# A change to a kernel

A Trainium2 kernel in raw Bass. Each change is traced through the code before it is run; then its result is given, and at the end why.

## The inputs

The reference program's inputs, by name, type and shape:

~~~text
L0_attn_hidden_states: float32 [2, 1024, 256]
L0_attn_Wq: float32 [2048, 256]
L0_attn_Wk: float32 [2048, 256]
L0_attn_Wv: float32 [2048, 256]
L0_attn_conv_q: float32 [2048, 4]
L0_attn_conv_k: float32 [2048, 4]
L0_attn_conv_v: float32 [2048, 4]
L0_attn_A_log: float32 [16]
L0_attn_dt_bias: float32 [2048]
L0_attn_Wsv: float32 [128, 128]
L0_attn_Wb1: float32 [32, 3]
L0_attn_bb1: float32 [32]
L0_attn_Wb2: float32 [1, 32]
L0_attn_bb2: float32 [1]
L0_attn_Wa1: float32 [32, 3]
L0_attn_ba1: float32 [32]
L0_attn_Wa2: float32 [1, 32]
L0_attn_ba2: float32 [1]
L0_attn_Wg1: float32 [128, 256]
L0_attn_Wg2: float32 [2048, 128]
L0_attn_bg2: float32 [2048]
L0_attn_norm_w: float32 [128]
L0_attn_Wo: float32 [256, 2048]
L0_ffn_w1: float32 [704, 256]
L0_ffn_w2: float32 [704, 256]
L0_ffn_w3: float32 [256, 704]
L1_attn_Wq: float32 [2048, 256]
L1_attn_Wk: float32 [512, 256]
L1_attn_Wv: float32 [512, 256]
L1_attn_Wo: float32 [256, 2048]
L1_attn_bo: float32 [256]
L1_ffn_w_gate_up: float32 [2048, 256]
L1_ffn_w_down: float32 [256, 1024]
L2_attn_wq: float32 [256, 256]
L2_attn_bq: float32 [256]
L2_attn_wk: float32 [256, 32]
L2_attn_bk: float32 [32]
L2_attn_wv: float32 [256, 32]
L2_attn_bv: float32 [32]
L2_attn_wo: float32 [256, 256]
L2_attn_bo: float32 [256]
L2_ffn_gate_weight: float32 [16, 256]
L2_ffn_fc_up_blocks_scale: float32 [16, 16, 128]
L2_ffn_fc_up_global_scale: float32 [1]
L2_ffn_fc_down_blocks_scale: float32 [16, 8, 256]
L2_ffn_fc_down_global_scale: float32 [1]
L2_ffn_fc_up_qweights: int32 [16, 256, 128]
L2_ffn_fc_down_qweights: int32 [16, 128, 256]
L3_attn_qkv_w: float32 [6144, 256]
L3_attn_out_w: float32 [256, 2048]
L3_attn_gate_w: float32 [2048, 256]
L3_attn_norm_w: float32 [2048]
L3_ffn_router_w: float32 [8, 256]
L3_ffn_w_gate: float32 [8, 256, 176]
L3_ffn_w_up: float32 [8, 256, 176]
L3_ffn_w_down: float32 [8, 176, 256]
L3_ffn_sw_gate: float32 [256, 704]
L3_ffn_sw_up: float32 [256, 704]
L3_ffn_sw_down: float32 [704, 256]
L3_ffn_shared_gate_w: float32 [256]
~~~

## The kernel

This version passes the check below. Parts that the changes do not touch are left out, as marked.

~~~python
from contextlib import ExitStack
import numpy as np
import concourse.bass as bass
from concourse import mybir
ALU = mybir.AluOpType
ACT = mybir.ActivationFunctionType
F32 = mybir.dt.float32
I32 = mybir.dt.int32
AX = mybir.AxisListType.X
ds = bass.ds
P = 128
B, S, D = 2, 1024, 256
NT = B * S // P
KD = D // P
GRP = 512
# ... lines 16 to 18 left out
class Chain:
    def __init__(self, eng, sem, base):
        self.eng, self.sem, self.base, self.n, self.at = eng, sem, base, 0, {}
    def did(self, instruction, *step):
        instruction.then_inc(self.sem, 1)
        self.n += 1
        self.at[step] = self.n
        return self.n
    def after(self, *step):
        self.need(self.at[step])
    def need(self, step):
        self.eng.wait_ge(self.sem, self.base + step)
    def link(self, instruction):
        self.need(self.did(instruction))
# ... lines 33 to 39 left out
    def sem(name):
        held.append(nc.alloc_semaphore(prefix + name))
        return held[-1]
# ... lines 43 to 47 left out
def load_and_norm(nc, T, ins):
    with ExitStack() as c:
        sb = lambda n, s: c.enter_context(nc.sbuf_tensor("n0" + n, s, F32))
        sem = stage_semaphores(nc, c, "n0")
# ... lines 52 to 60 left out
        with nc.Block() as block:
            @block.sync
            def _(sp):
# ... lines 64 to 68 left out
            def _(dve):
# ... lines 70 to 86 left out
            def _(act):
                def square(g):
                    act.wait_ge(centred, g + 1)
                    for t in range(C):
                        nc.scalar.activation(sq[:, g % 2, t], xn[:, g * C + t], ACT.Square, accum_out=var[:, g, t:t + 1]).then_inc(squared, 1)
# ... lines 92 to 101 left out
            def _(pool):
                nc.gpsimd.memset(T.mhalf[:], -0.5).then_inc(filled, 1)
                nc.gpsimd.memset(T.ones[:], 1.0).then_inc(filled, 1)
# ... lines 105 to 107 left out
                    nc.gpsimd.tensor_tensor(rstd[:, g], var[:, g], T.mhalf[:, 0:1].to_broadcast([P, C]), ALU.pow).then_inc(rstd_ready, 1)
            @block.tensor
            def _(pe):
                pe.wait_ge(ident_loaded, 16)
                for g in range(NG):
                    pe.wait_ge(xn_ready, g + 1)
                    for kd in range(KD):
                        for j in range(C):
                            last = nc.tensor.transpose(banks[:, g, kd, j * P:(j + 1) * P], xn[:, g * C + j, kd * P:(kd + 1) * P], T.ident[:])
                        last.then_inc(turned, 1)
def store_output(nc, T, out):
    with nc.semaphore("stored") as stored, nc.Block() as block:
        @block.sync
        def _(sp):
            sp.dma_start(out.rearrange("(t p) d -> p t d", p=P), T.x[:]).then_inc(stored, 16)
            sp.wait_ge(stored, 16)
H0 = 16
LV = 7
BL = 5
BW = 1 << BL
# ... lines 128 to 135 stand in the diff
def unit(t, off):
    return t - off if 0 <= t - off < NU0 else None
def delta_attention(nc, T, ins):
    with ExitStack() as c:
        sb = lambda n, s: c.enter_context(nc.sbuf_tensor("d_" + n, s, F32))
        sem = stage_semaphores(nc, c, "d_")
        wts = sb("wts", [P, 2, W_END])
        negA, bgh = sb("negA", [P, 2, 1]), sb("bgh", [P, 2, 1])
        wo = sb("wo", [P, 2, D])
        wsv, wg1 = sb("wsv", [P, P]), sb("wg1", [P, KD, P])
        g1T = sb("g1T", [P, B * S])
# ... lines 147 to 153 stand in the diff
        qkv = sb("qkv", [P, 3, 3, GRP])
        sqs = sb("sqs", [P, 7, GRP])
        vtok, tg = sb("vtok", [P, 4, GRP]), sb("tg", [P, 2, GRP])
        stat = sb("stat", [P, GRP])
        st, pw = sb("st", [P, 2, 5, NC]), sb("pw", [P, 3, 5, NC])
        sums = sb("sums", [P, 3, 3, NC])
        eq = sb("eq", [P, 4, NC])
        iu, ik, s3 = sb("iu", [P, 2, NC]), sb("ik", [P, NC]), sb("s3", [P, NC])
        hid, hid2 = sb("hid", [P, NC, 64]), sb("hid2", [P, NC, 64])
        hid3 = sb("hid3", [P, NC, 64])
        ba, bx = sb("ba", [P, NC, 2]), sb("bx", [P, NC])
        be, a1, rb = sb("be", [P, NC]), sb("a1", [P, NC]), sb("rb", [P, NC])
        z, mz, ez, lp = sb("z", [P, GRP]), sb("mz", [P, GRP]), sb("ez", [P, GRP]), sb("lp", [P, GRP])
        kF, kq = sb("kF", [P, 2, GRP]), sb("kq", [P, 2, 2, GRP])
        tot = sb("tot", [P, 2, 2 * GRP])
        MA, MB = sb("MA", [P, LV - BL + 2, GRP]), sb("MB", [P, BL + 2, P])
        TB, TT, Tm = sb("TB", [P, 2, P]), sb("TT", [P, 2, GRP]), sb("Tm", [P, GRP // 2])
        Xs = sb("Xs", [P, GRP // 2])
        khat, R, Dl = sb("khat", [P, GRP]), sb("R", [P, GRP]), sb("Dl", [P, GRP])
# ... lines 173 to 175 left out
        ms, rr = sb("ms", [P, NC]), sb("rr", [P, NC])
        psum = lambda n, s: c.enter_context(nc.psum_tensor("d_" + n, s, F32))
        fr = psum("fr", [P, 4, GRP])
        lpd, xy, ca, co = psum("lpd", [P, GRP]), psum("xy", [P, GRP]), psum("ca", [P, GRP]), psum("co", [P, GRP])
        tot_at = [2 * GRP - (2 * GRP >> lv) for lv in range(LV + 1)]
        const_loaded, consts_set, tail_set = sem("const_loaded"), sem("consts_set"), sem("tail_set")
        loaded = [sem("loaded0"), sem("loaded1")]
        next_loaded, next_summed, next_mm = sem("next_loaded"), sem("next_summed"), sem("next_mm")
        act_steps, pool_steps, dve_steps = sem("act_steps"), sem("pool_steps"), sem("dve_steps")
        proj_k, evac_k, proj_q, tail_q, evac_q, proj_v = sem("proj_k"), sem("evac_k"), sem("proj_q"), sem("tail_q"), sem("evac_q"), sem("proj_v")
        evac_v, early_added, silu, round_k, round_v, round_q = sem("evac_v"), sem("early_added"), sem("silu"), sem("round_k"), sem("round_v"), sem("round_q")
        vt_mm, vh_mm, err_ready, cross_ready, vh_sq, stat_mm = sem("vt_mm"), sem("vh_mm"), sem("err_ready"), sem("cross_ready"), sem("vh_sq"), sem("stat_mm")
        stat_read, sT_mm, st_sums, sums_ready, norms_ready, s3_ready = sem("stat_read"), sem("sT_mm"), sem("st_sums"), sem("sums_ready"), sem("norms_ready"), sem("s3_ready")
        wo_ready, eq_ready, hid_ready, hid_silu, beta_in, a1_ready = sem("wo_ready"), sem("eq_ready"), sem("hid_ready"), sem("hid_silu"), sem("beta_in"), sem("a1_ready")
        beta_exp, rb_ready, al_mm, z_ready, rb_mm, mz_ready = sem("beta_exp"), sem("rb_ready"), sem("al_mm"), sem("z_ready"), sem("rb_mm"), sem("mz_ready")
        ez_ready, sp_ready, w_exp, w_ready, kq1_ready, dg_mm = sem("ez_ready"), sem("sp_ready"), sem("w_exp"), sem("w_ready"), sem("kq1_ready"), sem("dg_mm")
        diag_ready, out_spread, tt5_ready, tt6_ready, kh_mm, s0_ready = sem("diag_ready"), sem("out_spread"), sem("tt5_ready"), sem("tt6_ready"), sem("kh_mm"), sem("s0_ready")
        tg_mm, osq_ready, og_ready, ss_mm, ms_ready, ms_last = sem("tg_mm"), sem("osq_ready"), sem("og_ready"), sem("ss_mm"), sem("ms_ready"), sem("ms_last")
        rr_ready, yo_mm = sem("rr_ready"), sem("yo_mm")
# ... lines 195 to 201 stand in the diff
        scaled_kq = {i: sem(f"scaled_kq_{i}") for i in (1, 3)}
        x_mm = {i: sem(f"x_mm_{i}") for i in (1, 2, 3, 4, 5, 6)}
        xs_ready = {i: sem(f"xs_ready_{i}") for i in (1, 2, 3, 4, 5, 6)}
        y_mm = {i: sem(f"y_mm_{i}") for i in (1, 2, 3, 4, 5)}
        tm_ready = {i: sem(f"tm_ready_{i}") for i in (2, 3, 4)}
        yt_mm = {i: sem(f"yt_mm_{i}") for i in (5, 6)}
        w_mm = {i: sem(f"w_mm_{i}") for i in (0, 1, 2, 3)}
        r_ready = {i: sem(f"r_ready_{i}") for i in (0, 1, 2, 3)}
        dl_mm = {i: sem(f"dl_mm_{i}") for i in (0, 1, 2, 3)}
        dl_ready = {i: sem(f"dl_ready_{i}") for i in (0, 1, 2, 3)}
        s_mm = {i: sem(f"s_mm_{i}") for i in (0, 1, 2, 3)}
        s_ready = {i: sem(f"s_ready_{i}") for i in (0, 1, 2, 3)}
        o_mm = {i: sem(f"o_mm_{i}") for i in (3,)}
        y_read = {i: sem(f"y_read_{i}") for i in (1,)}
        ch_ = lambda k: slice(k * P, (k + 1) * P)
        band = lambda r: slice(r * BW, (r + 1) * BW)
        blk = lambda k, r: slice(k * P + r * BW, k * P + (r + 1) * BW)
        level_pairs = lambda lv: pairs[:, lv * 64:(lv + 1) * 64] if lv < BL else pairs[:, BL * 64 + (lv - BL) * 256:BL * 64 + (lv - BL + 1) * 256]
        head = lambda u: u // 4
# ... lines 221 to 233 left out
        with nc.Block() as block:
            @block.sync
            def _(sp):
# ... lines 237 to 240 left out
                for h in range(1, H0):
                    if h >= 2:
                        last = 4 * (h - 2) + 3
                        sp.wait_ge(tg_mm, last + 1)
                        sp.wait_ge(mz_ready, last + 1)
# ... lines 246 to 251 left out
            def _(pe):
# ... lines 253 to 271 left out
                    return last
                def in_blocks(at_col, left, right, blocks, shift_in, shift_out):
                    for k in range(NC):
                        for r in blocks:
                            i, o = band(r + shift_in), band(r + shift_out)
                            last = nc.tensor.matmul(xy[o, at_col + k * BW:at_col + (k + 1) * BW], left(i, k, r), right(i, k, r), start=True, stop=True,
                                                    tile_position=(i.start, o.start), skip_group_check=True)
                    return last
                Tb = lambda x: lambda i, k, r: TB[i, x, k * BW:(k + 1) * BW]
                Xb = lambda i, k, r: Xs[i, k * BW:(k + 1) * BW]
                eye_b = lambda i, k, r: eye[i, :]
                low_b = lambda lv: lambda i, k, r: MB[i, lv, k * BW:(k + 1) * BW]
                next_b = lambda i, k, r: MA[i, 0, blk(k, r + 1)]
                for t in range(TURNS):
                    if (u := unit(t, 5)) is not None:
                        if u == 0:
                            pe.wait_ge(xs_ready[2], u + 1)
                        in_blocks(P, Xb, Tb(0), range(NB), 0, 0).then_inc(y_mm[2], 1)
                        pe.wait_ge(masked[3], u + 1)
                        pe.wait_ge(scaled_kq[3], u + 1)
# ... lines 292 to 298 stand in the diff
                            last = nc.tensor.matmul(fr[32 * r:32 * r + 32, 3, :], pick[:, e], sqs[:, j] if j < 7 else osq[:], start=(e == 0), stop=(e == 1),
                                                    tile_position=(0, 32 * r), skip_group_check=True)
                        last.then_inc(stat_mm, 1)
                    if (u := unit(t, 5)) is not None:
                        pe.wait_ge(tm_ready[2], u + 1)
                        in_blocks(0, low_b(3), Tb(1), range(NB), 0, 0).then_inc(x_mm[3], 1)
                        pe.wait_ge(masked[4], u + 1)
                        pe.wait_ge(scaled_kF[4], u + 1)
                        products(u, 5).then_inc(p_mm[5], 1)
                        pe.wait_ge(xs_ready[3], u + 1)
                        in_blocks(P, Xb, Tb(0), range(NB), 0, 0).then_inc(y_mm[3], 1)
                    if (u := unit(t, 3)) is not None:
                        pe.wait_ge(stat_read, u + 1)
                        for j in range(NC):
                            last = nc.tensor.transpose(fr[:, 3, ch_(j)], stat[:, ch_(j)], T.ident[:])
                        last.then_inc(sT_mm, 1)
                    if (u := unit(t, 6)) is not None:
                        if u >= NU0 - 1:
                            pe.wait_ge(s_ready[2], u + 1)
# ... lines 318 to 358 left out
                    if (u := unit(t, 6)) is not None:
                        if u >= NU0 - LAG:
                            if u >= NU0 - 4:
                                pe.wait_ge(osq_ready, u + 1)
                            for j in range(NC):
                                last = nc.tensor.matmul(fr[:, 2, j:j + 1], osq[:, ch_(j)], T.ones[:, 0:1], start=True, stop=True)
# ... lines 365 to 439 left out
                    if (u := unit(t, 2)) is not None:
                        if u == 0:
                            pe.wait_ge(const_loaded, 112)
                            for i, bank in enumerate((lpd, xy, ca, co)):
# ... lines 444 to 482 left out
                nc.tensor.matmul(fr[:, 0, 0:3], T.ones[:], T.f0sums[:, F0], start=True, stop=True).then_inc(next_mm, 1)
            @block.scalar
            def _(act):
                ch = Chain(act, act_steps, 0)
                for t in range(TURNS):
                    if (u := unit(t, 4)) is not None:
                        if u >= 2:
                            act.wait_ge(og_ready, u - 1)
                        act.wait_ge(tg_mm, u + 1)
                        nc.scalar.activation(tg[:, u % 2], fr[:, 1, :], ACT.Tanh, bias=bgh[:, head(u) % 2], scale=0.5)
                    if (u := unit(t, 2)) is not None:
                        if u >= 2:
                            act.wait_ge(early_added, n_second(u))
                        if first(u):
                            act.wait_ge(conv_q[2], u + 1)
                        nc.scalar.activation(qkv[:, u % 3], qkv[:, u % 3], ACT.Silu).then_inc(silu, 1)
                    if (u := unit(t, 4)) is not None:
                        act.wait_ge(x_mm[1], u + 1)
                        nc.scalar.activation(Xs[:, 0:P], xy[:, 0:P], ACT.Copy).then_inc(xs_ready[1], 1)
                    if (u := unit(t, 5)) is not None:
# ... lines 503 to 508 stand in the diff
                        act.wait_ge(round_k, u + 1)
                        nc.scalar.activation(sqs[:, 0], qkv[:, u % 3, 1], ACT.Square)
                        act.wait_ge(round_v, u + 1)
                        nc.scalar.activation(sqs[:, 1], qkv[:, u % 3, 2], ACT.Square)
                        act.wait_ge(err_ready, u + 1)
                        ch.did(nc.scalar.activation(sqs[:, 3], sqs[:, 5], ACT.Square), "err_sq", u)
                        act.wait_ge(round_q, u + 1)
                        nc.scalar.activation(sqs[:, 4], qkv[:, u % 3, 0], ACT.Square)
                    if (u := unit(t, 4)) is not None:
                        act.wait_ge(x_mm[2], u + 1)
                        nc.scalar.activation(Xs[:, 0:P], xy[:, 0:P], ACT.Copy).then_inc(xs_ready[2], 1)
                    if (u := unit(t, 5)) is not None:
                        act.wait_ge(dl_mm[2], u + 1)
                        nc.scalar.activation(Dl[:, ch_(2)], ca[:, 0:P], ACT.Copy).then_inc(dl_ready[2], 1)
                    if (u := unit(t, 2)) is not None:
                        ch.after("err_sq", u)
                        nc.scalar.activation(sqs[:, 5], sqs[:, 5], ACT.Abs)
                        act.wait_ge(cross_ready, u + 1)
                        nc.scalar.activation(sqs[:, 2], fr[:, 3, :], ACT.Square).then_inc(vh_sq, 1)
                        if u < 2:
                            act.wait_ge(vt_mm, u + 1)
                        nc.scalar.activation(vtok[:, u % 4], fr[:, 0, :], ACT.Copy)
                    if (u := unit(t, 0)) is not None:
                        if u % 4 == 0:
                            act.wait_ge(*w_loaded(u))
                            nc.scalar.activation(negA[:, head(u) % 2], w_of(u)[:, W_A:W_A + 1], ACT.Exp)
                    if (u := unit(t, 3)) is not None:
                        act.wait_ge(z_ready, u + 1)
                        ch.did(nc.scalar.activation(ez[:], z[:], ACT.Abs, bias=w_of(u)[:, W_DT:W_DT + 1]), "ez_abs", u)
                    if (u := unit(t, 1)) is not None:
                        if u % 4 == 0:
                            nc.scalar.mul(bgh[:, head(u) % 2], w_of(u)[:, W_BG:W_BG + 1], 0.5)
# ... lines 541 to 546 stand in the diff
                            last = nc.scalar.activation(MA[band(r), 2 + u % 2].rearrange("p (c r i) -> p c r i", c=NC, r=NB)[:, :, r], c3(MB[band(r), BL + u % 2]), ACT.Copy)
                        last.then_inc(out_spread, 1)
                        act.wait_ge(x_mm[3], u + 1)
                        nc.scalar.activation(Xs[:, 0:P], xy[:, 0:P], ACT.Copy).then_inc(xs_ready[3], 1)
                    if (u := unit(t, 2)) is not None:
                        if u < 2:
# ... lines 553 to 563 stand in the diff
                    if (u := unit(t, 1)) is not None:
                        if first(u):
                            if u == 0:
                                act.wait_ge(tail_set, 1)
                            if u < 2:
                                act.wait_ge(proj_k, u + 1)
                            nc.scalar.activation(tail[:, u % 2, 1, 0:3], fr[:, 0, GRP - 3:], ACT.Copy)
                    if (u := unit(t, 5)) is not None:
                        act.wait_ge(dl_mm[3], u + 1)
                        nc.scalar.activation(Dl[:, ch_(3)], ca[:, 0:P], ACT.Copy).then_inc(dl_ready[3], 1)
                    if (u := unit(t, 1)) is not None:
                        if u == 2:
                            act.wait_ge(proj_k, u + 1)
                        nc.scalar.activation(qkv[:, u % 3, 1], fr[:, 0, :], ACT.Copy, scale=tap(u, 1, 3)).then_inc(evac_k, 1)
                    if (u := unit(t, 3)) is not None:
                        act.wait_ge(sp_ready, u + 1)
                        nc.scalar.activation(tot[:, u % 2, 0:GRP], lp[:], ACT.Exp, scale=negA[:, head(u) % 2]).then_inc(w_exp, 1)
                    if (u := unit(t, 1)) is not None:
                        if first(u):
                            act.wait_ge(proj_v, u + 1)
# ... lines 584 to 600 left out
                    if (u := unit(t, 2)) is not None:
                        if u == 0:
                            for i, bank in enumerate((lpd, xy, ca, co)):
                                nc.scalar.activation(g1T[:, i * GRP:(i + 1) * GRP], bank[:], ACT.Copy)
                    if (u := unit(t, 5)) is not None:
                        if u >= NU0 - 1:
                            act.wait_ge(o_mm[3], u + 1)
                        nc.scalar.activation(osq[:], co[:], ACT.Square).then_inc(osq_ready, 1)
# ... lines 609 to 621 left out
                            act.wait_ge(proj_q, u + 1)
                        nc.scalar.activation(qkv[:, u % 3, 0], fr[:, 0, :], ACT.Copy, scale=tap(u, 0, 3)).then_inc(evac_q, 1)
                    if (u := unit(t, 4)) is not None:
                        act.wait_ge(kh_mm, u + 1)
                        nc.scalar.activation(khat[:], fr[:, 3, :], ACT.Copy)
                        act.wait_ge(yt_mm[6], u + 1)
                        nc.scalar.activation(odd(TT[0:64, u % 2], 64), mh(xy[0:64, 256:512], 64), ACT.Copy, scale=-1.0).then_inc(tt6_ready, 1)
                        act.wait_ge(dl_mm[0], u + 1)
                        nc.scalar.activation(Dl[:, ch_(0)], ca[:, 0:P], ACT.Copy).then_inc(dl_ready[0], 1)
                    if (u := unit(t, 1)) is not None:
                        if first(u):
                            nc.scalar.activation(tail[:, u % 2, 0, 0:3], fr[:, 0, GRP - 3:], ACT.Copy).then_inc(tail_q, 1)
                    if (u := unit(t, 2)) is not None:
                        act.wait_ge(hid_ready, u + 1)
                        nc.scalar.activation(hid[:], hid[:], ACT.Silu).then_inc(hid_silu, 1)
            @block.gpsimd
            def _(pool):
                ch = Chain(pool, pool_steps, 0)
                ch.link(nc.gpsimd.memset(pick[:], 0.0))
# ... lines 641 to 651 stand in the diff
                    v = kq[:, u % 2].rearrange("p x (m two h) -> p x m two h", two=2, h=h)[:, :, :, 1]
                    return nc.gpsimd.tensor_tensor(v, v, bc(bc(by_pair(u, lv)[:, :, 0], 2, h), 1, 2), ALU.mult)
                def scale_kF(u, lv):
                    f = even(kF[:, u % 2], 1 << lv)
                    return nc.gpsimd.tensor_tensor(f, f, bc(by_pair(u, lv)[:, :, 1], 2, 1 << lv), ALU.mult)
                def scale_tot(u, lv):
                    t_l = by_pair(u, lv)
                    t_n = tot[:, u % 2, tot_at[lv + 1]:tot_at[lv + 1] + (GRP >> lv) // 2]
                    return nc.gpsimd.tensor_tensor(t_n, t_l[:, :, 0], t_l[:, :, 1], ALU.mult)
                for t in range(TURNS):
                    if (u := unit(t, 3)) is not None:
                        pool.wait_ge(p_mm[1], u + 1)
                        scale_kF(u, 1)
                        scale_kq(u, 1).then_inc(scaled_kq[1], 1)
                        pool.wait_ge(p_mm[2], u + 1)
                        scale_kq(u, 2)
                        scale_kF(u, 2).then_inc(scaled_kF[2], 1)
                        pool.wait_ge(p_mm[3], u + 1)
                        scale_kF(u, 3)
                        scale_kq(u, 3).then_inc(scaled_kq[3], 1)
                        ch.did(scale_tot(u, 3), "scaled_tot[3]", u)
                        ch.after("scaled_tot[3]", u)
                        ch.did(scale_tot(u, 4), "scaled_tot[4]", u)
# ... lines 675 to 677 left out
                        ch.after("scaled_tot[4]", u)
                        ch.did(scale_tot(u, 5), "scaled_tot[5]", u)
                    if (u := unit(t, 4)) is not None:
                        nc.gpsimd.tensor_scalar(eq[:, u % 4], sums[:, u % 3, 0], 1e-5, 1e-11, ALU.mult, ALU.add).then_inc(eq_ready, 1)
                    if (u := unit(t, 3)) is not None:
                        ch.after("scaled_tot[5]", u)
# ... lines 684 to 691 left out
                    if (u := unit(t, 1)) is not None:
# ... lines 693 to 696 left out
                        ch.did(nc.gpsimd.tensor_tensor(pw[:, u % 3], st[:, u % 2], bc(half[:].to_broadcast([P, 5]), 2, NC), ALU.pow), "roots", u)
                        pool.wait_ge(sums_ready, u + 1)
                        nc.gpsimd.tensor_tensor(hid2[:], bc(sums[:, u % 3, 1], 2, 64), bc(mlp[:, 1], 1, NC), ALU.mult)
                        ch.after("roots", u)
                        ch.did(nc.gpsimd.tensor_tensor(hid[:], bc(pw[:, u % 3, 3], 2, 64), bc(mlp[:, 0], 1, NC), ALU.mult), "hid_0", u)
# ... lines 702 to 704 left out
                    if (u := unit(t, 1)) is not None:
                        ch.did(nc.gpsimd.tensor_tensor(iu[:, 0], pw[:, u % 3, 1], pw[:, u % 3, 2], ALU.mult), "norms_mul", u)
# ... lines 707 to 709 left out
                    if (u := unit(t, 1)) is not None:
                        ch.after("hid_0", u)
                        ch.did(nc.gpsimd.tensor_tensor(hid[:], hid[:], hid2[:], ALU.add), "hid_1", u)
                        ch.after("norms_mul", u)
# ... lines 714 to 716 left out
                    if (u := unit(t, 2)) is not None:
                        ch.did(scale_tot(u, 0), "scaled_tot[0]", u)
# ... lines 719 to 725 left out
                    if (u := unit(t, 2)) is not None:
                        ch.after("scaled_tot[0]", u)
                        ch.did(scale_tot(u, 1), "scaled_tot[1]", u)
                    if (u := unit(t, 1)) is not None:
                        if u == 0:
                            ch.after("hid_1", u)
                        nc.gpsimd.tensor_tensor(hid[:], hid[:], bc(mlp[:, 3], 1, NC), ALU.add)
                        pool.wait_ge(s3_ready, u + 1)
                        ch.did(nc.gpsimd.tensor_tensor(hid2[:], bc(s3[:], 2, 64), bc(mlp[:, 2], 1, NC), ALU.mult), "hid_2m", u)
# ... lines 735 to 737 left out
                    if (u := unit(t, 1)) is not None:
                        ch.after("hid_2m", u)
                        nc.gpsimd.tensor_tensor(hid[:], hid[:], hid2[:], ALU.add).then_inc(hid_ready, 1)
                    if (u := unit(t, 2)) is not None:
                        if u >= NU0 - 1:
                            ch.after("scaled_tot[1]", u)
                        scale_tot(u, 2)
                        pool.wait_ge(dg_mm, u + 1)
                        scale_kF(u, 0).then_inc(scaled_kF[0], 1)
            @block.vector
            def _(dve):
                ch = Chain(dve, dve_steps, 0)
                nc.vector.memset(tail[:], 0.0).then_inc(tail_set, 1)
                dve.wait_ge(tail_set, 1)
                def convolve(u, x, i):
                    into = qkv[:, u % 3, x, 3 - i:]
                    return nc.vector.scalar_tensor_tensor(into, fr[:, x // 2, 0:GRP - 3 + i], tap(u, x, i), into, ALU.mult, ALU.add)
                def mask(u, lv):
                    h = 1 << lv
                    t, a, o, n = (MB, lv, BL, 64) if lv < BL else (MA, lv - BL, 2, 256)
# ... lines 758 to 770 stand in the diff
                            nc.vector.tensor_tensor(early[:, :, :, 1], tail[:, u % 2, :, 1:4], bc(taps(u)[:, :, 1], 2, 3), ALU.mult)
                    if (u := unit(t, 3)) is not None:
                        if u >= 3:
                            dve.wait_ge(eq_ready, u - 2)
                        sv = fr[:, 3, :].rearrange("p (c r x) -> p r c x", c=NC, r=4)
                        nc.vector.tensor_copy(sums[:, u % 3], sv[:, 0:3, :, 1]).then_inc(sums_ready, 1)
                    if (u := unit(t, 2)) is not None:
# ... lines 778 to 785 stand in the diff
                        ch.after("tb_ready[4]", u)
                        nc.vector.transpose(TB[:, 1], TB[:, 0]).then_inc(tm_ready[4], 1)
                    if (u := unit(t, 4)) is not None:
                        dve.wait_ge(w_exp, u + 1)
                        nc.vector.tensor_scalar(tot[:, u % 2, 0:GRP], tot[:, u % 2, 0:GRP], TINY, -TINY, ALU.add, ALU.add).then_inc(w_ready, 1)
                    if (u := unit(t, 2)) is not None:
                        if u % 4 == 0:
                            dve.wait_ge(*w_loaded(u))
                        if u < 2:
                            dve.wait_ge(evac_k, u + 1)
                        ch.did(convolve(u, 1, 0), "conv_k[0]", u)
                    if (u := unit(t, 5)) is not None:
                        dve.wait_ge(p_mm[6], u + 1)
                        mask(u, 6).then_inc(masked[6], 1)
                    if (u := unit(t, 6)) is not None:
                        if u >= NU0 - LAG:
                            if u >= NU0 - 4 and u >= NU0 - LAG:
                                dve.wait_ge(ss_mm, u + 1 - (NU0 - LAG))
                            if u >= NU0 - 1:
                                dve.wait_ge(eq_ready, u + 1)
                            nc.vector.scalar_tensor_tensor(ms[:], fr[:, 2, 0:NC], 1.0 / (P * P), eq[:, u % 4], ALU.mult, ALU.add).then_inc(ms_last, 1)
                    if (u := unit(t, 2)) is not None:
                        ch.after("conv_k[0]", u)
                        ch.did(convolve(u, 1, 1), "conv_k[1]", u)
# ... lines 810 to 812 left out
                    if (u := unit(t, 2)) is not None:
                        ch.after("conv_k[1]", u)
                        convolve(u, 1, 2).then_inc(conv_k[2], 1)
                        dve.wait_ge(evac_v, u + 1)
                        ch.did(convolve(u, 2, 0), "conv_v[0]", u)
                        if not first(u):
                            nc.vector.tensor_reduce(esum[:], early[:], AX, ALU.add)
                    if (u := unit(t, 3)) is not None:
                        dve.wait_ge(norms_ready, u + 1)
                        ch.did(nc.vector.reciprocal(iu[:, 0], iu[:, 0]), "norms_inv", u)
# ... lines 823 to 831 left out
                    if (u := unit(t, 3)) is not None:
                        ch.after("norms_inv", u)
                        ch.did(nc.vector.tensor_tensor(s3[:], iu[:, 0], sums[:, u % 3, 2], ALU.mult), "s3_mul", u)
# ... lines 835 to 838 left out
                    if (u := unit(t, 3)) is not None:
                        ch.after("s3_mul", u)
                        nc.vector.tensor_scalar(s3[:], s3[:], -1.0, 1.0, ALU.mult, ALU.add).then_inc(s3_ready, 1)
                    if (u := unit(t, 2)) is not None:
                        if u == 0:
                            ch.after("conv_v[0]", u)
                        ch.did(convolve(u, 2, 1), "conv_v[1]", u)
# ... lines 846 to 849 left out
                    if (u := unit(t, 2)) is not None:
                        ch.after("conv_v[1]", u)
# ... lines 852 to 860 left out
                    if (u := unit(t, 2)) is not None:
# ... lines 862 to 864 left out
                        ch.did(convolve(u, 0, 0), "conv_q[0]", u)
                        ch.after("conv_q[0]", u)
                        ch.did(convolve(u, 0, 1), "conv_q[1]", u)
# ... lines 868 to 871 left out
                    if (u := unit(t, 2)) is not None:
                        ch.after("conv_q[1]", u)
# ... lines 874 to 885 left out
                    if (u := unit(t, 3)) is not None:
                        dve.wait_ge(hid_silu, u + 1)
                        ch.did(nc.vector.scalar_tensor_tensor(hid3[:], hid[:], 1.0, bc(mlp[:, 4], 1, NC), ALU.mult, ALU.mult), "hid_w", u)
                    if (u := unit(t, 4)) is not None:
                        ch.did(nc.vector.tensor_tensor(c3(TB[:, 0]), bc(eye[:], 1, NC), c3(MB[:, 0]), ALU.subtract), "tt0_ready", u)
                        ch.after("tt0_ready", u)
# ... lines 892 to 908 left out
                    if (u := unit(t, 3)) is not None:
                        if u == 0:
                            ch.after("hid_w", u)
                        ch.did(nc.vector.tensor_reduce(ba[:], hid3[:].rearrange("p c (m j) -> p c m j", m=2), AX, ALU.add), "ba_ready", u)
# ... lines 913 to 915 left out
                    if (u := unit(t, 3)) is not None:
                        ch.after("ba_ready", u)
# ... lines 918 to 922 left out
                    if (u := unit(t, 4)) is not None:
                        dve.wait_ge(y_mm[1], u + 1)
                        ch.did(nc.vector.tensor_tensor(TB[:, 0], TB[:, 0], xy[:, P:2 * P], ALU.subtract), "tb_ready[1]", u)
# ... lines 926 to 928 left out
                    if (u := unit(t, 4)) is not None:
                        ch.after("tb_ready[1]", u)
# ... lines 931 to 946 left out
                    if (u := unit(t, 3)) is not None:
                        dve.wait_ge(beta_exp, u + 1)
                        ch.did(nc.vector.tensor_scalar(be[:], be[:], 1.0, None, ALU.add), "be_1", u)
# ... lines 950 to 952 left out
                    if (u := unit(t, 3)) is not None:
                        ch.after("be_1", u)
                        nc.vector.reciprocal(be[:], be[:])
                    if (u := unit(t, 2)) is not None:
                        nc.vector.tensor_tensor(sqs[:, 6], fr[:, 3, :], qkv[:, u % 3, 2], ALU.mult).then_inc(cross_ready, 1)
                    if (u := unit(t, 4)) is not None:
                        dve.wait_ge(p_mm[3], u + 1)
                        mask(u, 3).then_inc(masked[3], 1)
                    if (u := unit(t, 3)) is not None:
                        dve.wait_ge(al_mm, u + 1)
                        nc.vector.tensor_tensor(z[:], qkv[:, u % 3, 1], fr[:, 1, :], ALU.mult).then_inc(z_ready, 1)
                    if (u := unit(t, 5)) is not None:
                        dve.wait_ge(s_mm[2], u + 1)
                        nc.vector.scalar_tensor_tensor(St[:, u % 2], St[:, u % 2], tot[:, u % 2, tot_at[LV] + 2:tot_at[LV] + 2 + 1], ca[:, 0:P], ALU.mult, ALU.add).then_inc(s_ready[2], 1)
                    if (u := unit(t, 4)) is not None:
                        dve.wait_ge(y_mm[2], u + 1)
                        ch.did(nc.vector.tensor_tensor(TB[:, 0], TB[:, 0], xy[:, P:2 * P], ALU.subtract), "tb_ready[2]", u)
                        ch.after("tb_ready[2]", u)
                        nc.vector.transpose(TB[:, 1], TB[:, 0]).then_inc(tm_ready[2], 1)
                    if (u := unit(t, 1)) is not None:
                        if not first(u):
                            nc.vector.tensor_tensor(early[:, :, :, 2], tail[:, u % 2, :, 2:5], bc(taps(u)[:, :, 2], 2, 3), ALU.mult)
# ... lines 975 to 983 stand in the diff
                    if (u := unit(t, 4)) is not None:
                        dve.wait_ge(out_spread, u + 1)
                        dve.wait_ge(p_mm[5], u + 1)
                        mask(u, 5)
                        dve.wait_ge(y_mm[3], u + 1)
                        ch.did(nc.vector.tensor_tensor(TB[:, 0], TB[:, 0], xy[:, P:2 * P], ALU.subtract), "tb_ready[3]", u)
                    if (u := unit(t, 2)) is not None:
                        dve.wait_ge(sT_mm, u + 1)
                        sv = fr[:, 3, :].rearrange("p (c r x) -> p r c x", c=NC, r=4)
                        nc.vector.tensor_scalar(st[:, u % 2, 4], sv[:, 0, :, 0], 1e-24, None, ALU.max)
                        sv = fr[:, 3, :].rearrange("p (c r x) -> p r c x", c=NC, r=4)
                        nc.vector.tensor_scalar(st[:, u % 2, 0:4], sv[:, :, :, 0], 1e-6, None, ALU.add).then_inc(st_sums, 1)
                    if (u := unit(t, 5)) is not None:
                        dve.wait_ge(w_mm[3], u + 1)
                        nc.vector.scalar_tensor_tensor(R[:, ch_(3)], vtok[:, u % 4, ch_(3)], pw[:, u % 3, 0, 3:3+1], ca[:, 0:P], ALU.mult, ALU.subtract).then_inc(r_ready[3], 1)
# ... lines 999 to 1011 stand in the diff
                            for i in range(2 * (t - TURNS + 4), 2 * (t - TURNS + 4) + 2):
                                ch.did(nc.vector.tensor_reduce(T.f0sums[:, i], T.f0w[:, i].rearrange("p (a f) -> p a f", a=3), AX, ALU.add, apply_absolute_value=True))
                        else:
                            ch.need(ch.n)
                            nc.vector.tensor_reduce(T.f0sums[:, F0], T.f0sums[:, 0:F0].rearrange("p t a -> p a t"), AX, ALU.add).then_inc(next_summed, 1)
                dve.wait_ge(next_mm, 1)
                ch.link(nc.vector.tensor_scalar(T.ternary[:], fr[:, 0, 0:3], 1.0 / (704 * D), 1e-8, ALU.mult, ALU.add))
                ch.link(nc.vector.reciprocal(T.ternary[:], T.ternary[:]))
BLK = 16
EX, SH = 8 * 176 // BLK, 704 // BLK
def feed_forward(nc, T, name, NTL, kind, w, weigh=None, blocks=None, prepare=None, raw=None, ternary=False, out=None, norms=NG):
    parts = 1 if kind == "relu2" else 2
    up_cols = parts * D
    TOTAL = NG * NTL
    TURN = min(5, NTL - 1)
    with ExitStack() as c:
        sb = lambda n, s: c.enter_context(nc.sbuf_tensor(name + n, s, F32))
        psum = lambda n, s: c.enter_context(nc.psum_tensor(name + n, s, F32))
        sem = stage_semaphores(nc, c, name)
# ... lines 1031 to 1037 left out
        pg, py = psum("pg", [P, 2, parts, GRP]), psum("py", [P, 2, GRP])
# ... lines 1039 to 1049 left out
        with nc.Block() as block:
            @block.sync
            def _(sp):
# ... lines 1053 to 1064 left out
            def _(pe):
# ... lines 1066 to 1112 left out
            def _(act):
                func = {"sigmoid": ACT.Sigmoid, "silu": ACT.Silu, "relu2": ACT.Relu}[kind]
                def square(g):
                    act.wait_ge(centred, g + 1)
                    nc.scalar.activation(sq[:], xn[:], ACT.Square).then_inc(squared, 1)
# ... lines 1118 to 1147 left out
            def _(pool):
# ... lines 1149 to 1153 left out
            def _(dve):
# ... lines 1155 to 1219 left out
def causal_attention(nc, T, ins):
    with ExitStack() as c:
        sb = lambda n, s: c.enter_context(nc.sbuf_tensor("c_" + n, s, F32))
        sem = stage_semaphores(nc, c, "c_")
        wqo, wkv = sb("wqo", [P, 3, 2 * D]), sb("wkv", [P, 2, 2 * D])
        mask, bias = sb("mask", [P, P]), sb("bias", [P, D])
# ... lines 1226 to 1233 left out
        sc, tp, po, py = psum("sc", [P, 2, 2, GRP]), psum("tp", [P, 2, GRP]), psum("po", [P, GRP]), psum("py", [P, GRP])
# ... lines 1235 to 1267 left out
        with nc.Block() as block:
            @block.sync
            def _(sp):
# ... lines 1271 to 1273 left out
                sp.dma_start(bias[:], ins["bo1"]).then_inc(consts, 16)
# ... lines 1275 to 1285 left out
            def _(pe):
# ... lines 1287 to 1333 left out
                for kd, into in enumerate((po, py)):
# ... lines 1335 to 1365 left out
            def _(act):
# ... lines 1367 to 1384 left out
                def probs(n):
# ... lines 1386 to 1391 left out
                    nc.scalar.activation(pr[:, n % 2, 0:w], sc[:, n % 2].rearrange("p k n -> p (k n)")[:, 0:w], ACT.Exp, bias=nmax[:, n % 4:n % 4 + 1],
# ... lines 1393 to 1400 left out
                nc.scalar.activation(sq[:], xn[:], ACT.Square).then_inc(squared, 1)
# ... lines 1402 to 1407 left out
                for kd, into in enumerate((po, py)):
# ... lines 1409 to 1431 left out
            def _(pool):
# ... lines 1433 to 1436 left out
                nc.gpsimd.tensor_tensor(T.x[:], T.x[:], bc(bias[:], 1, NT), ALU.add).then_inc(biased, 1)
            @block.vector
            def _(dve):
# ... lines 1440 to 1479 left out
def two_best(nc, ch, E, p, rest, key, sel, both, top, tot, order, weights, floor, parts=(0, 1, 2, 3)):
# ... lines 1481 to 1510 left out
def rotary_attention(nc, T, ins):
    with ExitStack() as c:
        sb = lambda n, s: c.enter_context(nc.sbuf_tensor("r_" + n, s, F32))
        sem = stage_semaphores(nc, c, "r_")
# ... lines 1515 to 1558 left out
        def add_cols(bank):
            before = max([u for u, k in enumerate(col_bank) if k == bank], default=None)
# ... lines 1561 to 1587 left out
        with nc.Block() as block:
            @block.sync
            def _(sp):
# ... lines 1591 to 1595 left out
            def _(pool):
# ... lines 1597 to 1619 left out
            def _(pe):
# ... lines 1621 to 1750 left out
            def _(act):
# ... lines 1752 to 1801 left out
                nc.scalar.activation(e1[:], e1[:], ACT.Ln, bias=T.ones[:, 0:1]).then_inc(softplus_ready, 1)
# ... lines 1803 to 1829 left out
            def _(dve):
# ... lines 1831 to 1902 left out
def decay_attention(nc, T, ins):
    with ExitStack() as c:
        sb = lambda n, s: c.enter_context(nc.sbuf_tensor("e_" + n, s, F32))
        sem = stage_semaphores(nc, c, "e_")
# ... lines 1907 to 1922 left out
        py = c.enter_context(nc.psum_tensor("e_py", [P, 2, GRP], F32))
# ... lines 1924 to 1939 left out
        with nc.Block() as block:
            @block.sync
            def _(sp):
# ... lines 1943 to 1950 left out
            def _(pe):
# ... lines 1952 to 1958 left out
                for n in range(N + 2):
                    g, hp = n // NU3, n % NU3
                    if n < N:
                        w = w_of(n)
                        pe.wait_ge(loaded[n % 3], 16 * (n // 3) + 16)
                        for x, w0 in enumerate((E_Q, E_K, E_G)):
# ... lines 1965 to 1977 left out
                    if u >= 0:
# ... lines 1979 to 1986 left out
                        if hu == NU3 - 1:
                            pe.wait_ge(summed, NU3 * (gu + 1))
                            m = into_mid()
                            for k in range(4):
                                last = nc.tensor.matmul(md[:, m, k:k + 1], acc[:, gu % 2, tk(k)], T.ones[:, 0:1], start=True, stop=True)
# ... lines 1992 to 2037 left out
            def _(act):
                for n in range(N + 1):
# ... lines 2040 to 2052 left out
                    if u >= 0:
# ... lines 2054 to 2059 left out
                        if hu == 0:
                            if gu >= 2:
                                act.wait_ge(ms_ready, gu - 1)
                            nc.scalar.activation(acc[:, gu % 2, :], o[:, u % 2, :], ACT.Square).then_inc(squared, 1)
                        else:
                            if u >= 2:
                                act.wait_ge(summed, u - 1)
                            nc.scalar.activation(osq[:, u % 2, :], o[:, u % 2, :], ACT.Square).then_inc(squared, 1)
# ... lines 2068 to 2077 left out
            def _(pool):
# ... lines 2079 to 2100 left out
            def _(dve):
                ch = Chain(dve, dve_steps, 0)
                for n in range(N + 2):
# ... lines 2104 to 2106 left out
                    if u >= 0 and u % NU3 == NU3 - 1:
# ... lines 2108 to 2110 left out
                        if gu in tiles_at:
                            t0, t1 = tiles_at[gu]
                            logits = md[:, s0 % 3, 4 + t0 * CG:4 + t1 * CG].rearrange("p (t e) -> p t e", e=CG)
                            ch.did(nc.vector.tensor_copy(lg[:, t0:t1], logits[:, :, 0:E3]))
# ... lines 2115 to 2174 left out
                    if n == ROUTE + 7:
                        dve.wait_ge(shared_ready, 1)
                        for copy in range(2):
                            ch.did(nc.vector.tensor_scalar(T.shared[:, :, copy], zs[:], 0.5, 0.5, ALU.mult, ALU.add))
def build_program(nc, ins, out, stages):
    with ExitStack() as c:
        sb = lambda n, s: c.enter_context(nc.sbuf_tensor(n, s, F32))
        T = Resident()
        T.x, T.xnT = sb("x_res", [P, NT, D]), sb("xnT", [P, KD, B * S])
        T.ident, T.ones, T.mhalf = sb("ident", [P, P]), sb("ones", [P, P]), sb("mhalf", [P, 1])
        T.ins = ins
        T.ternary = sb("ternary", [P, 3])
        T.w2, T.w3, T.shared = sb("w2", [P, NT, E2]), sb("w3", [P, NT, E3]), sb("shared", [P, NT, 2])
        T.out = out
        early = c.enter_context(ExitStack())
        T.f0w, T.f0sums = [early.enter_context(nc.sbuf_tensor(n, s, F32)) for n, s in (("f0w", [P, F0, 3 * D]), ("f0sums", [P, F0 + 1, 3]))]
# ... lines 2191 to 2200 left out
def ffn0(nc, T, ins):
    def quantise(ch, w, q, gs):
        for a in range(3):
            ch.did(nc.vector.tensor_scalar(w[:, a * D:(a + 1) * D], w[:, a * D:(a + 1) * D], T.ternary[:, a:a + 1], MAGIC, ALU.mult, ALU.add))
# ... lines 2205 to 2231 left out
RUN = [n for n, _ in STAGES]
# ... lines 2233 to 2320 left out
~~~

## The check

Each version is built for the chip and then run in the instruction-level simulator with its race detector on. The run must end, and the outputs must be finite and agree with the reference within bounds. A version can fail by a data race, a semaphore race, a deadlock, NaN or inf, wrong values, a read of memory that it has not written, or a refusal by the build. The simulator fills memory that was never written with NaN and refuses most reads of bytes that still belong to an earlier tile.

## Change 1, to the kernel above

~~~diff
--- before.py
+++ after.py
@@ -128,8 +128,6 @@
 NB = P // BW
 NC = GRP // P
 NU0 = H0 * B * S // GRP
-LOG1P_LEAD, LOG1P_ROOT = -0.008574676204512008, 2.483940926137737
-LOG1P_SQUARES = [(-1.8683545723971697, 1.9120043507065323), (-0.4113293644512823, 3.578474959787888), (0.9434700298840103, 1.4286725011231556)]
 TINY = 1e-10
 W_Q, W_K, W_V, W_CONV, W_DT, W_A, W_BG = 0, 256, 512, 768, 780, 781, 782
 W_O, W_G2, W_END = 783, 1039, 1167
@@ -147,7 +145,6 @@
         nw, mlp, mb2 = sb("nw", [P, 1]), sb("mlp", [P, 5, 64]), sb("mb2", [P, 2])
         pick = sb("pick", [P, 2, 32])
         half = sb("half", [P, 1])
-        shift, ezs = sb("shift", [P, 3]), sb("ezs", [P, 3, GRP])
         pairs = c.enter_context(nc.sbuf_tensor("d_pairs", [P, BL * 64 + (LV - BL) * 256], I32))
         eye = sb("eye", [P, BW])
         tail, early, esum = sb("tail", [P, B, 3, 6]), sb("early", [P, 3, 3, 3]), sb("esum", [P, 3, 3])
@@ -195,7 +192,7 @@
         conv_k = {i: sem(f"conv_k_{i}") for i in (2,)}
         conv_q = {i: sem(f"conv_q_{i}") for i in (2,)}
         conv_v = {i: sem(f"conv_v_{i}") for i in (2,)}
-        ezs_ready = {i: sem(f"ezs_ready_{i}") for i in (0, 2)}
+        log_ready = sem("log_ready")
         p_mm = {i: sem(f"p_mm_{i}") for i in (0, 1, 2, 3, 4, 5, 6)}
         masked = {i: sem(f"masked_{i}") for i in (0, 1, 2, 3, 4, 6)}
         scaled_kF = {i: sem(f"scaled_kF_{i}") for i in (0, 2, 4, 5, 6)}
@@ -292,7 +289,7 @@
                         products(u, 4).then_inc(p_mm[4], 1)
                     if (u := unit(t, 3)) is not None:
                         if u == 0:
-                            pe.wait_ge(consts_set, 11)
+                            pe.wait_ge(consts_set, 8)
                         pe.wait_ge(vh_sq, u + 1)
                         for j in range(8):
                             r, e = j % 4, j // 4
@@ -503,6 +500,7 @@
                         act.wait_ge(dl_mm[1], u + 1)
                         nc.scalar.activation(Dl[:, ch_(1)], ca[:, 0:P], ACT.Copy).then_inc(dl_ready[1], 1)
                     if (u := unit(t, 3)) is not None:
+                        nc.scalar.preload_act_table_set("natural_log_exp_and_others")
                         act.wait_ge(beta_in, u + 1)
                         nc.scalar.activation(be[:], bx[:], ACT.Exp, scale=-1.0).then_inc(beta_exp, 1)
                     if (u := unit(t, 2)) is not None:
@@ -541,6 +539,8 @@
                     if (u := unit(t, 3)) is not None:
                         ch.after("ez_abs", u)
                         nc.scalar.activation(ez[:], ez[:], ACT.Exp, scale=-1.0).then_inc(ez_ready, 1)
+                        act.wait_ge(ez_ready, u + 1)
+                        nc.scalar.activation(lp[:], ez[:], ACT.Ln, bias=T.ones[:, 0:1]).then_inc(log_ready, 1)
                     if (u := unit(t, 4)) is not None:
                         act.wait_ge(masked[4], u + 1)
                         for r in range(NB):
@@ -553,11 +553,7 @@
                             act.wait_ge(stat_mm, u + 1)
                         nc.scalar.activation(stat[:], fr[:, 3, :], ACT.Copy).then_inc(stat_read, 1)
                     if (u := unit(t, 3)) is not None:
-                        act.wait_ge(ez_ready, u + 1)
-                        nc.scalar.activation(ezs[:, 1], ez[:], ACT.Square, bias=shift[:, 1:2])
-                        nc.scalar.activation(ezs[:, 0], ez[:], ACT.Square, bias=shift[:, 0:1]).then_inc(ezs_ready[0], 1)
                         nc.scalar.activation(mz[:], z[:], ACT.Relu, bias=w_of(u)[:, W_DT:W_DT + 1]).then_inc(mz_ready, 1)
-                        nc.scalar.activation(ezs[:, 2], ez[:], ACT.Square, bias=shift[:, 2:3]).then_inc(ezs_ready[2], 1)
                     if (u := unit(t, 4)) is not None:
                         act.wait_ge(x_mm[4], u + 1)
                         nc.scalar.activation(Xs[:, 0:P], xy[:, 0:P], ACT.Copy).then_inc(xs_ready[4], 1)
@@ -641,11 +637,9 @@
                 nc.gpsimd.memset(pick[:, 0, 0:1], 1.0).then_inc(consts_set, 1)
                 nc.gpsimd.memset(pick[:, 1, 1:2], 1.0).then_inc(consts_set, 1)
                 nc.gpsimd.memset(half[:], 0.5).then_inc(consts_set, 1)
-                for i, (offset, _) in enumerate(LOG1P_SQUARES):
-                    nc.gpsimd.memset(shift[:, i:i + 1], offset).then_inc(consts_set, 1)
                 for t in (MA, MB, TT, Tm, osq):
                     nc.gpsimd.memset(t[:], 0.0).then_inc(consts_set, 1)
-                pool.wait_ge(consts_set, 11)
+                pool.wait_ge(consts_set, 8)
                 by_pair = lambda u, lv: tot[:, u % 2, tot_at[lv]:tot_at[lv + 1]].rearrange("p (m two) -> p m two", two=2)
                 def scale_kq(u, lv):
                     h = 1 << lv
@@ -758,13 +752,8 @@
                     gap = o + u % 2 - a
                     into = t[:, a:a + gap + 1:gap].rearrange("p x (m two h) -> p x m two h", two=2, h=h)[:, :, :, 1]
                     return nc.vector.copy_predicated(into, bc(mh(level_pairs(lv), h), 1, 2), lpd[:, 0:2 * n].rearrange("p (x m h) -> p x m h", x=2, h=h))
-                def factor(i):
-                    return nc.vector.scalar_tensor_tensor(lp[:], ezs[:, i], LOG1P_SQUARES[i][1], lp[:], ALU.add, ALU.mult)
                 for t in range(TURNS):
                     if (u := unit(t, 4)) is not None:
-                        dve.wait_ge(ezs_ready[2], u + 1)
-                        ch.after("factor[1]", u)
-                        ch.did(factor(2), "factor[2]", u)
                         nc.vector.tensor_tensor(rb[:], be[:], ik[:], ALU.mult).then_inc(rb_ready, 1)
                     if (u := unit(t, 2)) is not None:
                         if not first(u):
@@ -778,8 +767,9 @@
                         if not first(u):
                             nc.vector.tensor_tensor(early[:, :, :, 0], tail[:, u % 2, :, 0:3], bc(taps(u)[:, :, 0], 2, 3), ALU.mult)
                     if (u := unit(t, 4)) is not None:
-                        ch.after("factor[2]", u)
-                        nc.vector.scalar_tensor_tensor(lp[:], lp[:], LOG1P_LEAD, mz[:], ALU.mult, ALU.add).then_inc(sp_ready, 1)
+                        dve.wait_ge(log_ready, u + 1)
+                        dve.wait_ge(mz_ready, u + 1)
+                        nc.vector.tensor_tensor(lp[:], lp[:], mz[:], ALU.add).then_inc(sp_ready, 1)
                     if (u := unit(t, 5)) is not None:
                         dve.wait_ge(y_mm[4], u + 1)
                         ch.did(nc.vector.tensor_tensor(TB[:, 0], TB[:, 0], xy[:, P:2 * P], ALU.subtract), "tb_ready[4]", u)
@@ -975,9 +965,6 @@
                     if (u := unit(t, 4)) is not None:
                         dve.wait_ge(p_mm[4], u + 1)
                         mask(u, 4).then_inc(masked[4], 1)
-                    if (u := unit(t, 3)) is not None:
-                        dve.wait_ge(ez_ready, u + 1)
-                        ch.did(nc.vector.scalar_tensor_tensor(lp[:], ez[:], -LOG1P_ROOT, ez[:], ALU.add, ALU.mult), "poly", u)
                     if (u := unit(t, 7)) is not None:
                         xt = T.x[:, tok(u) // P + 1, :]
                         nc.vector.scalar_tensor_tensor(xt, fr[:, 2 + 1 // 2, (1 % 2) * D:(1 % 2 + 1) * D], rr[:, 1:1 + 1], xt, ALU.mult, ALU.add).then_inc(y_read[1], 1)
@@ -999,13 +986,6 @@
                     if (u := unit(t, 4)) is not None:
                         ch.after("tb_ready[3]", u)
                         nc.vector.transpose(TB[:, 1], TB[:, 0]).then_inc(tm_ready[3], 1)
-                    if (u := unit(t, 3)) is not None:
-                        if u == 0:
-                            ch.after("poly", u)
-                        dve.wait_ge(ezs_ready[0], u + 1)
-                        ch.did(factor(0), "factor[0]", u)
-                        ch.after("factor[0]", u)
-                        ch.did(factor(1), "factor[1]", u)
                     if t >= TURNS - 4:
                         dve.wait_ge(next_loaded, 16 * F0)
                         if t < TURNS - 1:
~~~

### Trace

**Step 1. The hunks.**
- H1 removes the `LOG1P_*` constants.
- H2 removes SBUF `shift` and `ezs`.
- H3 replaces `ezs_ready[0]` and `ezs_ready[2]` with `log_ready`.
- H4 and H9 lower the `consts_set` targets from 11 to 8 and drop three memsets.
- H5 adds `preload_act_table_set` before the Exp into `be`.
- H6 adds a wait on `ez_ready` and an ACT Ln from `ez` into `lp`.
- H7 drops three Squares and keeps the Relu into `mz`.
- H8, the vector hunks, removes `poly` and `factor(0..2)` with their waits. The last step of `lp` becomes `lp + mz`, behind `log_ready` and `mz_ready`.

**Step 2. The `consts_set` count.** `pick` column writes give 2, `half` gives 1, and the loop over `(MA, MB, TT, Tm, osq)` gives 5, so 8. Before, three `shift` memsets made 11. Eight is the total, so `wait_ge(consts_set, 8)` needs every increment. Whether a left-out line also waits on this semaphore cannot be seen.

**Step 3. The arithmetic.** Old value at `ez`=1: (1-2.4839)·1 = -1.4839. The factors are 2.666, 3.925 and 5.206, giving about -80.8, and times -0.008575 that is 0.693 = ln 2. So the old polynomial was log(1+ez) with a positive sign. The new `ACT.Ln` with `bias=T.ones[:, 0:1]` computes ln(ez+1), and adding `mz` = relu(z+dt) gives the same softplus. `ez` lies in (0,1], so Ln's argument is in (1,2] and stays finite.

**Step 4. Operands of Ln.** `T.ones` is filled by gpsimd in the first stage, long before this block, and the PE already uses it as an operand. It is a [P,1] fp32 SBUF pointer. `lp`, `ez` and `mz` are all [P,GRP] SBUF fp32, so the vector `tensor_tensor` is legal. The set name holds both exp and ln according to the Trainium skill (ScalarE: Activation LUTs), which also says the compiler back end puts a load before every activation that needs one. The same page lists Abs in every set as filler. Since a load is put before every activation that needs one, values do not hinge on the preload. Its builder call is not otherwise printed.

**Step 5. `ez` and `lp` on ACT.** Turn t=u+3: Abs into `ez` (step "ez_abs"), `ch.after`, Exp in place with `ez_ready` → u+1, `act.wait_ge(ez_ready, u + 1)`, then Ln. The read after write is closed by that wait. Does Ln of unit u overwrite an `lp` still in use? For u=1 (t=4), the earlier users are DVE's add for u=0, which incremented `sp_ready` to 1, and ACT's own `tot` Exp in turn 3 behind `wait_ge(sp_ready, 1)`. That Exp precedes Ln on the same queue, and `act.wait_ge(ez_ready, u + 1)` before Ln, an increment of a later ACT compute instruction, covers it. The next `ez_abs` overwrites `ez` after ACT's wait on `sp_ready`, which DVE raises only after its wait on `log_ready`, the previous Ln's increment. No other reader of `ez` remains, as `poly` is gone.

**Step 6. `lp` and `mz` on DVE.** Unit u in DVE turn u+4: `wait_ge(log_ready, u+1)`, `wait_ge(mz_ready, u+1)`, add in place, `sp_ready`. Each semaphore has a single incrementer, once per unit, so values are exact. The next Relu into `mz` (ACT turn u+4) stands after ACT's wait on `sp_ready` in turn u+3, so it follows the read.

**Step 7. `z`.** DVE rewrites `z` for u+1 in turn u+4, reading `fr[:, 1, :]`. ACT reads `z` in Abs and Relu. Formerly `ezs_ready[2]`, issued after the Relu, guarded this. Now `mz_ready` u+1 is awaited earlier in the same DVE turn, and it is the Relu's own increment; Abs is ahead of it. Closed.

**Step 8. `rb` loses its neighbours' waits.** `nc.vector.tensor_tensor(rb[:], be[:], ik[:], ...)` now opens DVE turn u+4 with no wait, while `reciprocal(be[:], be[:])` ran in turn u+3 on the same engine. The Trainium skill (VectorE: DVE Perf Modes) says DRAIN does not make such a read safe. Formerly `ch.after("factor[1]")` closed it. What is left after the reciprocal?
- Middle, u=10, t=13: unit(13,4)=9 runs `tb_ready[2]` with `ch.after("tb_ready[2]", u)`, after the reciprocal on the queue. That count covers the earlier writer.
- First, u=0, t=3: unit(3,4) is None, so no `tb_ready`. But unit(3,2)=1 issues `sqs[:, 6]` with `cross_ready` → 2 after the reciprocal. ACT waits `cross_ready` 2 for `vh_sq`, the PE waits `vh_sq` 2 for `stat_mm`, ACT then gives `stat_read`, the PE gives `sT_mm` 2, and DVE waits `sT_mm` 2 before `st`. That stands before turn 4. Closed by `dve.wait_ge(sT_mm, u + 1)`.
- Last, u=63 (NU0=16·2048/512=64), t=66: unit(66,2) is None, but unit(66,4)=62 gives `tb_ready[2]`. Closed.

The writer of `ik` is not printed; if it stands ahead of these points on DVE the same waits cover it.

**Step 9. `rb` overwritten under its reader.** `rb_mm`'s PE line is left out. For unit u-1, DVE waited `y_mm[3]` in turn u+3 before reaching this write. Those products use `kF`, which is presumably built from `rb`. The removed wait was not the only order here.

**Step 10. Other lines between the old waits.** From `poly` to the add, DVE issues, among others, the `xt` update, `mask(u,5)` behind `out_spread`, `st` behind `sT_mm`, R[3] behind `w_mm[3]`, the `sums` copy of `fr[:, 3]` after that `sT_mm`, and the `early` products. `early` columns read `tail`, written by ACT in the turn two or three before. DVE's wait on `hid_silu` in the turn before, or for the first head in turn 3 itself, follows `tail_q` on ACT. None leans on `ezs_ready`.

**Step 11. Cycles.** The add waits for `mz_ready` of ACT turn u+3. Before it in that turn ACT waits `masked[4]` and `x_mm[3]`, or at u=0 `stat_mm`, fed by DVE turn u+3 or earlier. The old first line of DVE turn u+4 waited for `ezs_ready[2]`, which ACT issued even later. ACT's wait on `sp_ready` u+1 stands after both Ln and Relu. No cycle appears.

**Step 12. Leftover names.** Printed lines hold no more `ezs`, `shift`, `poly` or `factor`. Both `ch.after` lookups for them went with their blocks.

**Step 13. Weighing.** No fault was found. The riskiest new access is the unguarded read of `be` by `rb`, closed by `sT_mm` for u=0 and by `tb_ready[2]` afterwards. What remains is left-out code and the preload call. The forecast is a pass.

Verdict before the run: it passes the check (chance of passing: 82 in 100).

### Result

The version passed the check.

## Why change 1 passed

A near version deadlocked:

~~~text
DeadlockException: Deadlock detected!
simulate(): machine quiescent with 41 timeline(s) still parked — deadlock:
  core 0 I-232: parked on SemWait { wait: SyncWait { sync_type: semaphore, id: 159, ant_name: Some("d_tg_mm"), wait_mode: sem_ge_imm, wait_value: Some(4), wait_reg: None }, receive_overhead_ns: 0 }
  core 0 I-23469: parked on SemWait { wait: SyncWait { sync_type: semaphore, id: 128, ant_name: Some("d_stat_mm"), wait_mode: sem_ge_imm, wait_value: Some(1), wait_reg: None }, receive_overhead_ns: 8 }
[cut]
~~~

From that version to this one:

~~~diff
--- before.py
+++ after.py
@@ -290,5 +290,5 @@
                     if (u := unit(t, 3)) is not None:
                         if u == 0:
-                            pe.wait_ge(consts_set, 11)
+                            pe.wait_ge(consts_set, 8)
                         pe.wait_ge(vh_sq, u + 1)
                         for j in range(8):
~~~

The easiest place to break was the count on `consts_set`. With the three `shift` memsets gone, two increments follow the `pick` columns, one follows `half`, and five come from the loop over `(MA, MB, TT, Tm, osq)`: eight in all. `pe.wait_ge(consts_set, 8)` asks for exactly that.

The near version still had `pe.wait_ge(consts_set, 11)` there. A wait above the total of all increments never ends; this rule follows from the code.

The PE stops in its `u == 0` pass, before the matmuls whose last one does `last.then_inc(stat_mm, 1)`. The message shows a wait on `d_stat_mm` for 1, likely ACT's `act.wait_ge(stat_mm, u + 1)` at unit 0. It also shows `d_tg_mm` for 4, which is `sp.wait_ge(tg_mm, last + 1)` at `h` = 2, where `last` is 3. The PE's own park is not among the printed lines, so it is likely rather than shown.

The new softplus holds through `act.wait_ge(ez_ready, u + 1)` before the Ln and DVE's waits on `log_ready` and `mz_ready` before `lp + mz`. On the chip: not run.

The trace in hindsight. The forecast was right, and step 2 decided it: eight increments against a wait for 8.

Step 1 is false in "H4 and H9": the hunk that drops the memsets is the eighth, and the vector hunks are the ninth to twelfth.

Step 9 is false in "Those products use `kF`": `y_mm[3]` follows `in_blocks(P, Xb, Tb(0), range(NB), 0, 0)`. Its link to `rb` rests on left-out lines.

Step 12 is false in "Both `ch.after` lookups": four went, for "factor[0]", "factor[1]", "factor[2]" and "poly".

Step 8 rested on the unseen writer of `ik`. The pass settles, for the simulator, the doubts over left-out `consts_set` waits, the preload call and the `rb` ordering.

To carry over. When a change removes instructions that increment a counted semaphore, recount the remaining increments and compare the sum with every wait on it, on each engine.
